# A change to a kernel

A Trainium2 kernel in raw Bass. Each change is traced through the code before it is run; then its result is given, and at the end why.

## The inputs

From the reference program:

~~~python
kernel_name = 'mk_conv_preact_d1_conv_nhwc384_r2_3da043'
_drawn_inputs = setup_inputs
def setup_inputs(seed: int=0):
    np.random.seed(seed)
    _w = jnp.asarray
    def _rec_inputs():
        import jax
        import jax.numpy as jnp
        _gk = jax.random.key(seed)
        x = 0.0001064 + 1 * jax.random.normal(jax.random.fold_in(_gk, 1), (2, 128, 128, 192), jnp.float32)
        return x
    x = _rec_inputs()
    def _L0_conv_setup():
        import jax, jax.numpy as jnp
        import numpy as np
        WINDOW = (1, 5, 20)
        FILL = 1.0
        def box_sum(x, axis, w):
            if w == 1:
                return x
            lo = w // 2
            hi = w - lo - 1
            xm = jnp.moveaxis(x, axis, -1)
            shp = xm.shape
            xr = xm.reshape(-1, 1, shp[-1])
            k = jnp.ones((1, 1, w), x.dtype)
            y = jax.lax.conv_general_dilated(xr, k, window_strides=(1,), padding=[(lo, hi)])
            return jnp.moveaxis(y.reshape(shp), -1, axis)
        key = jax.random.key(seed)
        x = jax.random.normal(key, (2, 128, 128, 192), dtype=jnp.float32)
        return {'x': x}
    _L0_conv_all = _L0_conv_setup()
    _L0_conv_in = {k: v for k, v in _L0_conv_all.items() if k in ()}
    del _L0_conv_all
    return {'x': x}
def setup_inputs(seed=0):
    import zlib
    import numpy as np
    out = dict(_drawn_inputs(seed))
    spreads = {}
    factors = {}
    for name, (base, spread) in spreads.items():
        noise = np.random.default_rng([zlib.crc32(name.encode()), seed]).standard_normal(out[name].shape)
        drawn = base * np.exp(spread * noise) if base else spread * noise
        out[name] = jnp.asarray(drawn.astype(out[name].dtype))
    for name, factor in factors.items():
        out[name] = (out[name] * factor).astype(out[name].dtype)
    return out
~~~

## The kernel

This version passes the check below.

~~~python
from contextlib import ExitStack
import concourse.bass as bass
from concourse import mybir
F32 = mybir.dt.float32
ALU = mybir.AluOpType
ACT = mybir.ActivationFunctionType
AX = mybir.AxisListType
BATCH, ROWS, W, C = 2, 128, 128, 192
GROUPS = 32
GC = C // GROUPS
W_WIN, C_WIN = 5, 20
W_LO = W_WIN // 2
C_LO = C_WIN // 2
C_HI = C_WIN - C_LO - 1
EPS = 1e-5
TINY = 1e-26
CA = 128
CB = C - CA
NA = CA + C_LO
B0 = CA - C_HI - 1
NB = C - B0
PAIR = 2
STEP = 8
PPS = STEP // PAIR
STEPS = ROWS // STEP
TOTAL = BATCH * STEPS
PCOLS = PAIR * C
TILES = PCOLS // 128
QUAD = 2
SLOTS = 24
HOME = (8, 0)
CHUNK = 32
CHUNKS = ROWS // CHUNK
SPC = CHUNK // STEP
STATS_STEPS = 3
SHARES = ((0, 11), (11, 22), (22, 32))
COEF_STEP = CHUNKS * STATS_STEPS
HALF_COUNT = CHUNK * GC // 2
TRIPLES = 2 * CHUNKS
def static(v):
    return isinstance(v, int)
def wait_count(eng, sem, count):
    if not static(count) or count > 0:
        eng.wait_ge(sem, count)
def window_ratio_kernel(nc, x, out):
    ctx = ExitStack()
    with ctx:
        sb = lambda name, shape: ctx.enter_context(nc.sbuf_tensor(name, shape, F32))
        ps = lambda name: ctx.enter_context(nc.psum_tensor(name, [128, 512], F32))
        sem = lambda name: ctx.enter_context(nc.semaphore(name))
        xs = sb("xs", [128, SLOTS * STEP, C])
        xc = [sb(f"xc{i}", [128, PPS, PCOLS]) for i in range(2)]
        xc2 = [sb(f"xc2_{i}", [128, PPS, PCOLS]) for i in range(2)]
        s2 = [sb(f"s2_{i}", [128, PCOLS]) for i in range(2)]
        u = [sb(f"u_{i}", [128, PCOLS]) for i in range(2)]
        r0 = [sb(f"r0_{i}", [128, PCOLS]) for i in range(2)]
        q = [sb(f"q_{i}", [128, PCOLS]) for i in range(2)]
        t1 = sb("t1", [128, PPS, PCOLS])
        t2 = sb("t2", [128, PPS, PCOLS])
        b5 = sb("b5", [128, W])
        b5d = sb("b5d", [128, W])
        b20a = sb("b20a", [128, NA])
        b20b = sb("b20b", [128, PAIR, NB])
        b20a_r = [sb(f"b20a_r{b}", [128, NA]) for b in range(BATCH)]
        b20b_r = [sb(f"b20b_r{b}", [128, PAIR, NB]) for b in range(BATCH)]
        mean_c = [sb(f"mean_c{b}", [128, C]) for b in range(BATCH)]
        averager = sb("averager", [128, 128])
        tiny_bias = sb("tiny_bias", [128, 1])
        triples = sb("triples", [128, GROUPS, TRIPLES, 3])
        dev = sb("dev", [128, GROUPS, TRIPLES])
        mean_sum = sb("mean_sum", [128, GROUPS])
        dev_sum = sb("dev_sum", [128, GROUPS])
        m2_sum = sb("m2_sum", [128, GROUPS])
        ssq_c = sb("ssq_c", [128, CA + 2 * CB])
        inv_var = sb("inv_var", [128, 2])
        S = [ps("S0"), ps("S1")]
        U = [ps("U0"), ps("U1")]
        D = [ps("D0"), ps("D1")]
        N = [ps("N0"), ps("N1")]
        mean_ps = D[0][:, PCOLS:PCOLS + GROUPS]
        var_ps = D[1][:, PCOLS:PCOLS + 2]
        loaded = [[sem(f"loaded{b}_{j}") for j in range(CHUNKS)] for b in range(BATCH)]
        consts_ready = sem("consts_ready")
        pool_own = sem("pool_own")
        dve_own = sem("dve_own")
        mean_sum_ready = sem("mean_sum_ready")
        mean_in_psum = sem("mean_in_psum")
        ssq_ready = sem("ssq_ready")
        var_in_psum = sem("var_in_psum")
        mean_ready = sem("mean_ready")
        b20_ready = sem("b20_ready")
        xc_ready = sem("xc_ready")
        xc2_ready = sem("xc2_ready")
        s_ready = sem("s_ready")
        u_ready = sem("u_ready")
        s2_ready = sem("s2_ready")
        us_ready = sem("us_ready")
        d_ready = sem("d_ready")
        n_ready = sem("n_ready")
        r0_ready = sem("r0_ready")
        q_ready = sem("q_ready")
        t1_ready = sem("t1_ready")
        t2_ready = sem("t2_ready")
        ratio_ready = sem("ratio_ready")
        out_ready = sem("out_ready")
        stored = [sem("stored0"), sem("stored1")]
        block = ctx.enter_context(nc.Block())
        def x_rows(step, b, first=0, count=STEP):
            at = (step - b * STEPS + HOME[b]) * STEP + first
            return xs[:, bass.ds(at, count), :]
        def dram_rows(t, b, step, count):
            return t[b, bass.ds((step - b * STEPS) * STEP, count * STEP), :, :].rearrange("h w c -> w h c")
        def load_second_half(sp, t):
            sp.wait_ge(stored[t % 2], 16 * (t // 2 + 1))
            at = (HOME[0] + t) * STEP
            sp.dma_start(xs[:, at:at + STEP, :], dram_rows(x, 1, STEPS + STEPS // 2 + t, 1))\
              .then_inc(loaded[1][CHUNKS // 2 + t // SPC], 16)
        @block.sync
        def _(sp):
            for j in range(CHUNKS):
                sp.dma_start(xs[:, (HOME[0] + j * SPC) * STEP:(HOME[0] + (j + 1) * SPC) * STEP, :],
                             dram_rows(x, 0, j * SPC, SPC)).then_inc(loaded[0][j], 16)
            for j in range(CHUNKS // 2):
                sp.dma_start(xs[:, (HOME[1] + j * SPC) * STEP:(HOME[1] + (j + 1) * SPC) * STEP, :],
                             dram_rows(x, 1, STEPS + j * SPC, SPC)).then_inc(loaded[1][j], 16)
            def store(t, b, parity):
                sp.wait_ge(out_ready, (PPS // QUAD) * (t + 1))
                sp.dma_start(dram_rows(out, b, t, 1), x_rows(t, b)).then_inc(stored[parity], 16)
            reused = STEPS // 2
            for t in range(reused):
                store(t, 0, t % 2)
                if t:
                    load_second_half(sp, t - 1)
            store(reused, 0, 0)
            load_second_half(sp, reused - 1)
            store(reused + 1, 0, 1)
            with sp.Fori(reused // 2 + 1, STEPS // 2) as i:
                store(2 * i, 0, 0)
                store(2 * i + 1, 0, 1)
            with sp.Fori(STEPS // 2, STEPS) as i:
                store(2 * i, 1, 0)
                store(2 * i + 1, 1, 1)
            for parity in range(2):
                sp.wait_ge(stored[parity], 16 * TOTAL // 2)
        def wait_loaded(eng, b, chunk):
            eng.wait_ge(loaded[b][chunk], 16 * SPC if b and chunk >= CHUNKS // 2 else 16)
        @block.gpsimd
        def _(pool):
            own = [0]
            def band(ap, conditions):
                nc.gpsimd.memset(ap, 1.0).then_inc(pool_own, 1)
                own[0] += 1
                for base, channel, pattern in conditions:
                    pool.wait_ge(pool_own, own[0])
                    nc.gpsimd.affine_select(out=ap, in_=ap, compare_op=ALU.is_ge, fill=0.0, base=base,
                                            pattern=pattern, channel_multiplier=channel)\
                      .then_inc(pool_own, 1)
                    own[0] += 1
            band(b5[:, :], [(W_LO, -1, [[1, W]]), (W_LO, 1, [[-1, W]])])
            band(b20a[:, :], [(C_HI, -1, [[1, NA]]), (C_LO, 1, [[-1, NA]])])
            band(b20b[:, :, :], [
                (B0 - CA + C_HI, -1, [[CB, PAIR], [1, NB]]), (CA - B0 + C_LO, 1, [[-CB, PAIR], [-1, NB]]),
                (0, 1, [[-CB, PAIR], [0, NB]]), (CB - 1, -1, [[CB, PAIR], [0, NB]])])
            pool.wait_ge(pool_own, own[0])
            nc.gpsimd.memset(averager[:, :], 1.0 / (TRIPLES * 128)).then_inc(consts_ready, 1)
            def centre(t, b, buf):
                wait_count(pool, s_ready, PPS * (t - 1))
                wait_count(pool, xc2_ready, t - 1)
                rows = x_rows(t, b).rearrange("p (n r) c -> p n r c", r=PAIR)
                for c0, c1 in ((0, CA), (CA, C)):
                    to = xc[buf][:, :, PAIR * c0:PAIR * c1].rearrange("p n (r c) -> p n r c", r=PAIR)
                    mean = mean_c[b][:, c0:c1].unsqueeze(1).unsqueeze(1).to_broadcast([128, PPS, PAIR, c1 - c0])
                    last = nc.gpsimd.tensor_tensor(to, rows[:, :, :, c0:c1], mean, ALU.subtract)
                last.then_inc(xc_ready, 1)
            for b in range(BATCH):
                for j in range(CHUNKS):
                    wait_loaded(pool, b, j)
                pool.wait_ge(mean_ready, b + 1)
                if b == 0:
                    centre(0, b, 0)
                    centre(1, b, 1)
                with pool.Fori(b * STEPS // 2 + (b == 0), (b + 1) * STEPS // 2) as i:
                    centre(2 * i, b, 0)
                    centre(2 * i + 1, b, 1)
        @block.scalar
        def _(act):
            def square_xc(t, buf):
                act.wait_ge(xc_ready, t + 1)
                wait_count(act, u_ready, PPS * (t - 1))
                nc.scalar.activation(xc2[buf][:, :, :], xc[buf][:, :, :], ACT.Square).then_inc(xc2_ready, 1)
            def first_stage(n, k):
                act.wait_ge(s_ready, n + 1)
                wait_count(act, n_ready, n - 1)
                nc.scalar.activation(s2[k % 2][:, :], S[k % 2][:, 0:PCOLS], ACT.Square).then_inc(s2_ready, 1)
                act.wait_ge(u_ready, n + 1)
                wait_count(act, d_ready, n - 1)
                nc.scalar.activation(u[k % 2][:, :], U[k % 2][:, 0:PCOLS], ACT.Copy).then_inc(us_ready, 1)
            def invert(n, k):
                act.wait_ge(d_ready, n + 1)
                wait_count(act, q_ready, n - 1)
                nc.scalar.activation(r0[k % 2][:, :], D[k % 2][:, 0:PCOLS], ACT.Abs_reciprocal_sqrt,
                                     bias=tiny_bias[:, 0:1]).then_inc(r0_ready, 1)
                act.wait_ge(r0_ready, n + 1)
                wait_count(act, t2_ready, n - 1)
                nc.scalar.activation(q[k % 2][:, :], r0[k % 2][:, :], ACT.Square).then_inc(q_ready, 1)
            def two_steps(i, last=False):
                for k in range(2 * PPS):
                    n = 2 * PPS * i + k
                    if not (last and k == 2 * PPS - 1):
                        first_stage(n + 1, k + 1)
                    invert(n, k)
                    if k % PPS == 1 and not (last and k > PPS):
                        square_xc(2 * i + k // PPS + 1, (k // PPS + 1) % 2)
            act.wait_ge(consts_ready, 2)
            square_xc(0, 0)
            first_stage(0, 0)
            two_steps(0)
            with act.Fori(1, TOTAL // 2 - 1) as i:
                two_steps(i)
            two_steps(TOTAL // 2 - 1, last=True)
        @block.tensor
        def _(pe):
            def first_stage(n, t, k):
                pair, buf = k % PPS, (k // PPS) % 2
                tiles = lambda a: [a[buf][:, pair, 128 * j:128 * (j + 1)] for j in range(TILES)]
                if k % PPS == 0:
                    pe.wait_ge(xc_ready, t + 1)
                wait_count(pe, s2_ready, n - 1)
                for j, tile in enumerate(tiles(xc)):
                    mm = nc.tensor.matmul(S[k % 2][:, 128 * j:128 * (j + 1)], tile, b5[:, :], start=True, stop=True)
                mm.then_inc(s_ready, 1)
                if k % PPS == 0:
                    pe.wait_ge(xc2_ready, t + 1)
                wait_count(pe, us_ready, n - 1)
                for j, tile in enumerate(tiles(xc2)):
                    mm = nc.tensor.matmul(U[k % 2][:, 128 * j:128 * (j + 1)], tile, b5d[:, :], start=True, stop=True)
                mm.then_inc(u_ready, 1)
            def box20(bank, data, b):
                o = bank[:, 0:PCOLS].rearrange("p (r c) -> p r c", r=PAIR)
                nc.tensor.matmul(o[:, 0, 0:NA], data[:, 0:128], b20a_r[b][:, :], start=True, stop=False,
                                 skip_group_check=True)
                nc.tensor.matmul(o[:, 1, 0:NA], data[:, 128:256], b20a_r[b][:, :], start=False, stop=False,
                                 skip_group_check=True)
                return nc.tensor.matmul(o[:, :, B0:C], data[:, 256:384], b20b_r[b][:, :, :], start=False, stop=True,
                                        skip_group_check=True)
            def second_stage(n, k, b, extra=None):
                pe.wait_ge(us_ready, n + 1)
                wait_count(pe, t1_ready, n - 1)
                mm = box20(D[k % 2], u[k % 2], b)
                if extra is not None:
                    mm = extra()
                mm.then_inc(d_ready, 1)
                pe.wait_ge(s2_ready, n + 1)
                wait_count(pe, t2_ready, n - 1)
                box20(N[k % 2], s2[k % 2], b).then_inc(n_ready, 1)
            def average_means(b):
                pe.wait_ge(mean_sum_ready, b + 1)
                return nc.tensor.matmul(mean_ps, averager[:, :], mean_sum[:, :], start=True, stop=True)
            def average_squares(b):
                pe.wait_ge(ssq_ready, b + 1)
                nc.tensor.matmul(var_ps[:, 0:1], ssq_c[:, 0:CA], averager[:, 0:1], start=True, stop=True)
                return nc.tensor.matmul(var_ps[:, 1:2], ssq_c[:, CA:CA + 2 * CB], averager[:, 0:1],
                                        start=True, stop=True)
            def two_steps(i, b, last=False, extras=None):
                for k in range(2 * PPS):
                    n = 2 * PPS * i + k
                    if not (last and k == 2 * PPS - 1):
                        first_stage(n + 1, 2 * i + (k + 1) // PPS, k + 1)
                    second_stage(n, k, b, (extras or {}).get(k))
            pe.wait_ge(consts_ready, 2)
            average_means(0).then_inc(mean_in_psum, 1)
            average_squares(0).then_inc(var_in_psum, 1)
            first_stage(0, 0, 0)
            pe.wait_ge(b20_ready, 1)
            two_steps(0, 0)
            with pe.Fori(1, COEF_STEP // 2) as i:
                two_steps(i, 0)
            two_steps(COEF_STEP // 2, 0, extras={0: lambda: average_means(1), 7: lambda: average_squares(1)})
            two_steps(COEF_STEP // 2 + 1, 0)
            pe.wait_ge(b20_ready, 2)
            with pe.Fori(STEPS // 2, TOTAL // 2 - 1) as i:
                two_steps(i, 1)
            two_steps(TOTAL // 2 - 1, 1, last=True)
        @block.vector
        def _(dve):
            own = [0]
            def link(ins):
                own[0] += 1
                ins.then_inc(dve_own, 1)
                dve.wait_ge(dve_own, own[0])
            def measure(b, chunk, g0, g1):
                for g in range(g0, g1):
                    rows = xs[:, bass.ds((HOME[b] + SPC * chunk) * STEP, CHUNK), g * GC:(g + 1) * GC]
                    to = triples[:, g, bass.ds(2 * chunk, 2), :].rearrange("p a b -> p (a b)")
                    last = nc.vector.bn_stats(to, rows)
                return last
            def sum_means():
                nc.vector.tensor_reduce(mean_sum[:, :], triples[:, :, :, 1], AX.X, ALU.add).then_inc(mean_sum_ready, 1)
            def spread_mean(b):
                mean_g = mean_ps.unsqueeze(2)
                nc.vector.tensor_copy(mean_c[b][:, :].rearrange("p (g c) -> p g c", g=GROUPS),
                                      mean_g.to_broadcast([128, GROUPS, GC])).then_inc(mean_ready, 1)
                link(nc.vector.tensor_tensor(dev[:, :, :], triples[:, :, :, 1],
                                             mean_g.to_broadcast([128, GROUPS, TRIPLES]), ALU.subtract))
            def sum_squares():
                link(nc.vector.tensor_tensor(dev[:, :, :], dev[:, :, :], dev[:, :, :], ALU.mult))
                link(nc.vector.tensor_reduce(dev_sum[:, :], dev[:, :, :], AX.X, ALU.add))
                link(nc.vector.tensor_reduce(m2_sum[:, :], triples[:, :, :, 2], AX.X, ALU.add))
                link(nc.vector.scalar_tensor_tensor(m2_sum[:, :], dev_sum[:, :], float(HALF_COUNT), m2_sum[:, :],
                                                    ALU.mult, ALU.add))
                link(nc.vector.tensor_copy(ssq_c[:, 0:C].rearrange("p (g c) -> p g c", g=GROUPS),
                                           m2_sum[:, :].unsqueeze(2).to_broadcast([128, GROUPS, GC])))
                nc.vector.tensor_copy(ssq_c[:, C:C + CB], ssq_c[:, CA:C]).then_inc(ssq_ready, 1)
            def fold_variance(b):
                link(nc.vector.tensor_scalar(inv_var[:, :], var_ps, 1.0 / HALF_COUNT, EPS, ALU.mult, ALU.add))
                link(nc.vector.reciprocal(inv_var[:, :], inv_var[:, :]))
                nc.vector.tensor_scalar(b20a_r[b][:, :], b20a[:, :], inv_var[:, 0:1], None, ALU.mult)
                nc.vector.tensor_scalar(b20b_r[b][:, :, :], b20b[:, :, :], inv_var[:, 1:2], None, ALU.mult)\
                  .then_inc(b20_ready, 1)
            def quotient(n, k):
                dve.wait_ge(q_ready, n + 1)
                nc.vector.scalar_tensor_tensor(t1[:, k, :], D[k % 2][:, 0:PCOLS], -TINY, q[k % 2][:, :],
                                               ALU.add, ALU.mult).then_inc(t1_ready, 1)
                dve.wait_ge(n_ready, n + 1)
                nc.vector.scalar_tensor_tensor(t2[:, k, :], N[k % 2][:, 0:PCOLS], TINY, q[k % 2][:, :],
                                               ALU.add, ALU.mult).then_inc(t2_ready, 1)
            def finish(t, n, k, b):
                f = lambda a: a[:, k - QUAD + 1:k + 1, :].rearrange("p a b -> p (a b)")
                rows = x_rows(t, b, PAIR * (k - QUAD + 1), PAIR * QUAD).rearrange("p a b -> p (a b)")
                dve.wait_ge(t2_ready, n + 1)
                nc.vector.scalar_tensor_tensor(f(t1), f(t1), 2.0, f(t2), ALU.add, ALU.mult)\
                  .then_inc(ratio_ready, 1)
                dve.wait_ge(ratio_ready, (PPS // QUAD) * t + k // QUAD + 1)
                nc.vector.scalar_tensor_tensor(rows, f(t1), 1.0, rows, ALU.min, ALU.add).then_inc(out_ready, 1)
            def step(t, b, before=None):
                for k in range(PPS):
                    n = PPS * t + k
                    if before and k in before:
                        before[k]()
                    quotient(n, k)
                    if k % QUAD == QUAD - 1:
                        finish(t, n, k, b)
            nc.vector.memset(tiny_bias[:, :], -TINY)
            dve.wait_ge(consts_ready, 1)
            link(nc.vector.tensor_scalar(b5d[:, :], b5[:, :], -float(W_WIN), None, ALU.mult))
            for e in range(W_LO):
                for w in (e, W - 1 - e):
                    last = nc.vector.tensor_scalar(b5d[:, w:w + 1], b5[:, w:w + 1], -float(W_LO + 1 + e), None,
                                                   ALU.mult)
            last.then_inc(consts_ready, 1)
            for j in range(CHUNKS):
                wait_loaded(dve, 0, j)
                last = measure(0, j, 0, GROUPS)
            link(last)
            sum_means()
            dve.wait_ge(mean_in_psum, 1)
            spread_mean(0)
            sum_squares()
            dve.wait_ge(var_in_psum, 1)
            fold_variance(0)
            for j in range(CHUNKS):
                wait_loaded(dve, 1, j)
                for s, (g0, g1) in enumerate(SHARES):
                    step(STATS_STEPS * j + s, 0)
                    last = measure(1, j, g0, g1)
            link(last)
            sum_means()
            def take_mean():
                dve.wait_ge(q_ready, PPS * COEF_STEP + 1)
                spread_mean(1)
            step(COEF_STEP, 0, before={0: take_mean})
            sum_squares()
            def take_variance():
                dve.wait_ge(q_ready, PPS * (COEF_STEP + 2))
                fold_variance(1)
            step(COEF_STEP + 1, 0, before={PPS - 1: take_variance})
            with dve.Fori(COEF_STEP + 2, STEPS) as t:
                step(t, 0)
            with dve.Fori(STEPS, TOTAL) as t:
                step(t, 1)
def kernel(x):
    import numpy as np
    import concourse.bacc as bacc
    from concourse.bass_utils import run_bass_kernel_spmd
    nc = bacc.Bacc("TRN2", target_bir_lowering=False, num_devices=1)
    x = np.ascontiguousarray(x)
    x_dram = nc.dram_tensor("x", x.shape, F32, kind="ExternalInput").ap()
    out_dram = nc.dram_tensor("out", x.shape, F32, kind="ExternalOutput").ap()
    window_ratio_kernel(nc, x_dram, out_dram)
    r = run_bass_kernel_spmd(nc, [{"x": x}], core_ids=[0])
    return r.results[0]["out"]
~~~

## The check

Each version is built for the chip and then run in the instruction-level simulator with its race detector on. The run must end, and the outputs must be finite and agree with the reference within bounds. A version can fail by a data race, a semaphore race, a deadlock, NaN or inf, wrong values, a read of memory that it has not written, or a refusal by the build. The simulator fills memory that was never written with NaN and refuses most reads of bytes that still belong to an earlier tile. The race detector takes semaphore waits and drains, with what follows from them, as order. Queue order serves between TensorE's matmuls and transposes, except in the row-tile case below; on another engine it does not order a compute instruction's write after an earlier compute instruction's read, whatever the distance. It also counts as data races, when nothing orders them, two engines on one PSUM bank and 32-partition quadrant, reads included; two matmuls from different row tiles of one tiling mode into one bank and quadrant; and two Pool instructions in which different Q7 cores both read or both write the same 16 partitions, the cores being counted from each operand's start partition. A wait on an engine's compute instruction covers its earlier compute instructions. Most reads of SBUF or PSUM bytes last written under another tensor's name are refused, padding included.

## Change 1, to the kernel above

~~~diff
--- before.py
+++ after.py
@@ -32,11 +32,15 @@
 CHUNK = 32
 CHUNKS = ROWS // CHUNK
 SPC = CHUNK // STEP
-STATS_STEPS = 3
-SHARES = ((0, 11), (11, 22), (22, 32))
-COEF_STEP = CHUNKS * STATS_STEPS
+STATS_FROM = 5
+STATS_STEPS = 2
+COEF_STEP = STEPS - 2
+MEAN_PAIR, VAR_PAIR = 0, 5
 HALF_COUNT = CHUNK * GC // 2
 TRIPLES = 2 * CHUNKS
+RAW = STEPS // 2
+LOADS = 8
+LOAD_STEPS = STEPS // LOADS
 def static(v):
     return isinstance(v, int)
 def wait_count(eng, sem, count):
@@ -65,6 +69,9 @@
         b20b_r = [sb(f"b20b_r{b}", [128, PAIR, NB]) for b in range(BATCH)]
         mean_c = [sb(f"mean_c{b}", [128, C]) for b in range(BATCH)]
         averager = sb("averager", [128, 128])
+        c1_row = sb("c1_row", [128, W])
+        c1_mean = sb("c1_mean", [128, PCOLS])
+        mean_tiles = sb("mean_tiles", [128, CA + 2 * CB])
         tiny_bias = sb("tiny_bias", [128, 1])
         triples = sb("triples", [128, GROUPS, TRIPLES, 3])
         dev = sb("dev", [128, GROUPS, TRIPLES])
@@ -79,7 +86,15 @@
         N = [ps("N0"), ps("N1")]
         mean_ps = D[0][:, PCOLS:PCOLS + GROUPS]
         var_ps = D[1][:, PCOLS:PCOLS + 2]
-        loaded = [[sem(f"loaded{b}_{j}") for j in range(CHUNKS)] for b in range(BATCH)]
+        mean_tiles_ps = D[1][:, PCOLS + 2:PCOLS + 4]
+        loaded0 = [sem(f"loaded0_{j}") for j in range(LOADS)]
+        loaded1 = [sem(f"loaded1_{j}") for j in range(CHUNKS)]
+        raw_copied = sem("raw_copied")
+        raw_kept = sem("raw_kept")
+        mean_tiles_ready = sem("mean_tiles_ready")
+        mean_tiles_in_psum = sem("mean_tiles_in_psum")
+        c1_mean_ready = sem("c1_mean_ready")
+        raw_centred = sem("raw_centred")
         consts_ready = sem("consts_ready")
         pool_own = sem("pool_own")
         dve_own = sem("dve_own")
@@ -99,6 +114,7 @@
         n_ready = sem("n_ready")
         r0_ready = sem("r0_ready")
         q_ready = sem("q_ready")
+        measured = sem("measured")
         t1_ready = sem("t1_ready")
         t2_ready = sem("t2_ready")
         ratio_ready = sem("ratio_ready")
@@ -110,31 +126,41 @@
             return xs[:, bass.ds(at, count), :]
         def dram_rows(t, b, step, count):
             return t[b, bass.ds((step - b * STEPS) * STEP, count * STEP), :, :].rearrange("h w c -> w h c")
-        def load_second_half(sp, t):
-            sp.wait_ge(stored[t % 2], 16 * (t // 2 + 1))
-            at = (HOME[0] + t) * STEP
-            sp.dma_start(xs[:, at:at + STEP, :], dram_rows(x, 1, STEPS + STEPS // 2 + t, 1))\
-              .then_inc(loaded[1][CHUNKS // 2 + t // SPC], 16)
+        def tiles_of(rows, c0, c1):
+            return rows.rearrange("p (n r) c -> p n r c", r=PAIR)[:, :, :, c0:c1]
+        def raw_box(n, count=1):
+            flat = xs[:, 0:RAW * STEP, :].rearrange("p r c -> p (r c)")
+            return flat[:, bass.ds(n * PCOLS, count * PCOLS)]
+        def centre(eng, ops, t, b, buf):
+            wait_count(eng, s_ready, PPS * (t - 1))
+            wait_count(eng, xc2_ready, t - 1)
+            for c0, c1 in ((0, CA), (CA, C)):
+                to = xc[buf][:, :, PAIR * c0:PAIR * c1].rearrange("p n (r c) -> p n r c", r=PAIR)
+                mean = mean_c[b][:, c0:c1].unsqueeze(1).unsqueeze(1).to_broadcast([128, PPS, PAIR, c1 - c0])
+                last = ops.tensor_tensor(to, tiles_of(x_rows(t, b), c0, c1), mean, ALU.subtract)
+            last.then_inc(xc_ready, 1)
         @block.sync
         def _(sp):
-            for j in range(CHUNKS):
-                sp.dma_start(xs[:, (HOME[0] + j * SPC) * STEP:(HOME[0] + (j + 1) * SPC) * STEP, :],
-                             dram_rows(x, 0, j * SPC, SPC)).then_inc(loaded[0][j], 16)
-            for j in range(CHUNKS // 2):
-                sp.dma_start(xs[:, (HOME[1] + j * SPC) * STEP:(HOME[1] + (j + 1) * SPC) * STEP, :],
-                             dram_rows(x, 1, STEPS + j * SPC, SPC)).then_inc(loaded[1][j], 16)
+            for j in range(LOADS):
+                at = (HOME[0] + j * LOAD_STEPS) * STEP
+                sp.dma_start(xs[:, at:at + LOAD_STEPS * STEP, :],
+                             dram_rows(x, 0, j * LOAD_STEPS, LOAD_STEPS)).then_inc(loaded0[j], 16)
             def store(t, b, parity):
                 sp.wait_ge(out_ready, (PPS // QUAD) * (t + 1))
                 sp.dma_start(dram_rows(out, b, t, 1), x_rows(t, b)).then_inc(stored[parity], 16)
-            reused = STEPS // 2
-            for t in range(reused):
+            def load1(t):
+                at = (HOME[1] + t) * STEP
+                sp.dma_start(xs[:, at:at + STEP, :], dram_rows(x, 1, STEPS + t, 1)).then_inc(loaded1[t // SPC], 16)
+            for t in range(RAW + 1):
                 store(t, 0, t % 2)
+                if t < RAW:
+                    sp.wait_ge(s2_ready, PPS * (t + 1))
+                    load1(t)
                 if t:
-                    load_second_half(sp, t - 1)
-            store(reused, 0, 0)
-            load_second_half(sp, reused - 1)
-            store(reused + 1, 0, 1)
-            with sp.Fori(reused // 2 + 1, STEPS // 2) as i:
+                    sp.wait_ge(stored[(t - 1) % 2], 16 * ((t - 1) // 2 + 1))
+                    load1(RAW + t - 1)
+            store(RAW + 1, 0, 1)
+            with sp.Fori(RAW // 2 + 1, STEPS // 2) as i:
                 store(2 * i, 0, 0)
                 store(2 * i + 1, 0, 1)
             with sp.Fori(STEPS // 2, STEPS) as i:
@@ -142,8 +168,8 @@
                 store(2 * i + 1, 1, 1)
             for parity in range(2):
                 sp.wait_ge(stored[parity], 16 * TOTAL // 2)
-        def wait_loaded(eng, b, chunk):
-            eng.wait_ge(loaded[b][chunk], 16 * SPC if b and chunk >= CHUNKS // 2 else 16)
+        def wait_loaded1(eng, chunk):
+            eng.wait_ge(loaded1[chunk], 16 * SPC)
         @block.gpsimd
         def _(pool):
             own = [0]
@@ -163,78 +189,118 @@
                 (0, 1, [[-CB, PAIR], [0, NB]]), (CB - 1, -1, [[CB, PAIR], [0, NB]])])
             pool.wait_ge(pool_own, own[0])
             nc.gpsimd.memset(averager[:, :], 1.0 / (TRIPLES * 128)).then_inc(consts_ready, 1)
-            def centre(t, b, buf):
+            def copy_raw(t, buf):
                 wait_count(pool, s_ready, PPS * (t - 1))
-                wait_count(pool, xc2_ready, t - 1)
-                rows = x_rows(t, b).rearrange("p (n r) c -> p n r c", r=PAIR)
                 for c0, c1 in ((0, CA), (CA, C)):
                     to = xc[buf][:, :, PAIR * c0:PAIR * c1].rearrange("p n (r c) -> p n r c", r=PAIR)
-                    mean = mean_c[b][:, c0:c1].unsqueeze(1).unsqueeze(1).to_broadcast([128, PPS, PAIR, c1 - c0])
-                    last = nc.gpsimd.tensor_tensor(to, rows[:, :, :, c0:c1], mean, ALU.subtract)
-                last.then_inc(xc_ready, 1)
-            for b in range(BATCH):
-                for j in range(CHUNKS):
-                    wait_loaded(pool, b, j)
-                pool.wait_ge(mean_ready, b + 1)
-                if b == 0:
-                    centre(0, b, 0)
-                    centre(1, b, 1)
-                with pool.Fori(b * STEPS // 2 + (b == 0), (b + 1) * STEPS // 2) as i:
-                    centre(2 * i, b, 0)
-                    centre(2 * i + 1, b, 1)
+                    last = nc.gpsimd.tensor_copy(to, tiles_of(x_rows(t, 0), c0, c1))
+                last.then_inc(raw_copied, 1)
+            def centre_raw(t):
+                box = raw_box(PPS * t, PPS).rearrange("p (n w) -> p n w", n=PPS)
+                nc.gpsimd.tensor_tensor(box, box, c1_mean[:, :].unsqueeze(1).to_broadcast([128, PPS, PCOLS]),
+                                        ALU.subtract).then_inc(raw_centred, 1)
+            for t in range(RAW):
+                if t % LOAD_STEPS == 0:
+                    pool.wait_ge(loaded0[t // LOAD_STEPS], 16)
+                copy_raw(t, t % 2)
+            for j in range(RAW // LOAD_STEPS, LOADS):
+                pool.wait_ge(loaded0[j], 16)
+            pool.wait_ge(c1_mean_ready, 1)
+            pool.wait_ge(raw_kept, PPS * RAW)
+            pool.wait_ge(s_ready, PPS * RAW)
+            centre_raw(0)
+            pool.wait_ge(mean_ready, 1)
+            centre(pool, nc.gpsimd, 1, 0, 1)
+            centre_raw(1)
+            with pool.Fori(1, RAW // 2) as i:
+                for buf in range(2):
+                    centre(pool, nc.gpsimd, 2 * i + buf, 0, buf)
+                    centre_raw(2 * i + buf)
+            with pool.Fori(RAW // 2, STEPS // 2) as i:
+                for buf in range(2):
+                    centre(pool, nc.gpsimd, 2 * i + buf, 0, buf)
+            for j in range(CHUNKS):
+                wait_loaded1(pool, j)
+            pool.wait_ge(mean_ready, 2)
+            with pool.Fori(STEPS // 2, STEPS) as i:
+                for buf in range(2):
+                    centre(pool, nc.gpsimd, 2 * i + buf, 1, buf)
         @block.scalar
         def _(act):
             def square_xc(t, buf):
                 act.wait_ge(xc_ready, t + 1)
                 wait_count(act, u_ready, PPS * (t - 1))
                 nc.scalar.activation(xc2[buf][:, :, :], xc[buf][:, :, :], ACT.Square).then_inc(xc2_ready, 1)
-            def first_stage(n, k):
-                act.wait_ge(s_ready, n + 1)
+            def first_stage(n, t, k, raw):
+                if raw:
+                    act.wait_ge(raw_centred, t + 1)
+                    source = raw_box(n)
+                else:
+                    act.wait_ge(s_ready, n + 1)
+                    source = S[k % 2][:, 0:PCOLS]
                 wait_count(act, n_ready, n - 1)
-                nc.scalar.activation(s2[k % 2][:, :], S[k % 2][:, 0:PCOLS], ACT.Square).then_inc(s2_ready, 1)
+                nc.scalar.activation(s2[k % 2][:, :], source, ACT.Square).then_inc(s2_ready, 1)
                 act.wait_ge(u_ready, n + 1)
                 wait_count(act, d_ready, n - 1)
                 nc.scalar.activation(u[k % 2][:, :], U[k % 2][:, 0:PCOLS], ACT.Copy).then_inc(us_ready, 1)
-            def invert(n, k):
+            def take_root(n, k):
                 act.wait_ge(d_ready, n + 1)
                 wait_count(act, q_ready, n - 1)
                 nc.scalar.activation(r0[k % 2][:, :], D[k % 2][:, 0:PCOLS], ACT.Abs_reciprocal_sqrt,
                                      bias=tiny_bias[:, 0:1]).then_inc(r0_ready, 1)
+            def square_root(n, k):
                 act.wait_ge(r0_ready, n + 1)
                 wait_count(act, t2_ready, n - 1)
                 nc.scalar.activation(q[k % 2][:, :], r0[k % 2][:, :], ACT.Square).then_inc(q_ready, 1)
-            def two_steps(i, last=False):
+            def square_xc(t, pair, buf):
+                if pair == 0:
+                    act.wait_ge(xc_ready, t + 1)
+                    wait_count(act, u_ready, PPS * (t - 1))
+                ins = nc.scalar.activation(xc2[buf][:, pair, :], xc[buf][:, pair, :], ACT.Square)
+                if pair == PPS - 1:
+                    ins.then_inc(xc2_ready, 1)
+            def two_steps(i, raw=False, to_raw=False, last=False):
                 for k in range(2 * PPS):
                     n = 2 * PPS * i + k
-                    if not (last and k == 2 * PPS - 1):
-                        first_stage(n + 1, k + 1)
-                    invert(n, k)
-                    if k % PPS == 1 and not (last and k > PPS):
-                        square_xc(2 * i + k // PPS + 1, (k // PPS + 1) % 2)
+                    end = k == 2 * PPS - 1
+                    if not (last and end):
+                        first_stage(n + 1, 2 * i + (k + 1) // PPS, k + 1, to_raw if end else raw)
+                    take_root(n, k)
+                    if not (last and k >= PPS):
+                        square_xc(2 * i + k // PPS + 1, k % PPS, (k // PPS + 1) % 2)
+                    square_root(n, k)
             act.wait_ge(consts_ready, 2)
-            square_xc(0, 0)
-            first_stage(0, 0)
-            two_steps(0)
-            with act.Fori(1, TOTAL // 2 - 1) as i:
+            for n in range(PPS * RAW):
+                act.wait_ge(s_ready, n + 1)
+                nc.scalar.activation(raw_box(n), S[n % 2][:, 0:PCOLS], ACT.Copy).then_inc(raw_kept, 1)
+            for pair in range(PPS):
+                square_xc(0, pair, 0)
+            first_stage(0, 0, 0, True)
+            two_steps(0, True, True)
+            with act.Fori(1, RAW // 2 - 1) as i:
+                two_steps(i, True, True)
+            two_steps(RAW // 2 - 1, True, False)
+            with act.Fori(RAW // 2, TOTAL // 2 - 1) as i:
                 two_steps(i)
             two_steps(TOTAL // 2 - 1, last=True)
         @block.tensor
         def _(pe):
-            def first_stage(n, t, k):
-                pair, buf = k % PPS, (k // PPS) % 2
-                tiles = lambda a: [a[buf][:, pair, 128 * j:128 * (j + 1)] for j in range(TILES)]
-                if k % PPS == 0:
-                    pe.wait_ge(xc_ready, t + 1)
-                wait_count(pe, s2_ready, n - 1)
-                for j, tile in enumerate(tiles(xc)):
-                    mm = nc.tensor.matmul(S[k % 2][:, 128 * j:128 * (j + 1)], tile, b5[:, :], start=True, stop=True)
-                mm.then_inc(s_ready, 1)
+            def box5(bank, data, k, weights):
+                for j in range(TILES):
+                    tile = data[(k // PPS) % 2][:, k % PPS, 128 * j:128 * (j + 1)]
+                    mm = nc.tensor.matmul(bank[k % 2][:, 128 * j:128 * (j + 1)], tile, weights[:, :],
+                                          start=True, stop=True)
+                return mm
+            def first_stage(n, t, k, raw):
+                if not raw:
+                    if k % PPS == 0:
+                        pe.wait_ge(xc_ready, t + 1)
+                    wait_count(pe, s2_ready, n - 1)
+                    box5(S, xc, k, b5).then_inc(s_ready, 1)
                 if k % PPS == 0:
                     pe.wait_ge(xc2_ready, t + 1)
                 wait_count(pe, us_ready, n - 1)
-                for j, tile in enumerate(tiles(xc2)):
-                    mm = nc.tensor.matmul(U[k % 2][:, 128 * j:128 * (j + 1)], tile, b5d[:, :], start=True, stop=True)
-                mm.then_inc(u_ready, 1)
+                box5(U, xc2, k, b5d).then_inc(u_ready, 1)
             def box20(bank, data, b):
                 o = bank[:, 0:PCOLS].rearrange("p (r c) -> p r c", r=PAIR)
                 nc.tensor.matmul(o[:, 0, 0:NA], data[:, 0:128], b20a_r[b][:, :], start=True, stop=False,
@@ -256,27 +322,42 @@
             def average_means(b):
                 pe.wait_ge(mean_sum_ready, b + 1)
                 return nc.tensor.matmul(mean_ps, averager[:, :], mean_sum[:, :], start=True, stop=True)
+            def average_tiles(to, data):
+                for j in range(2):
+                    mm = nc.tensor.matmul(to[:, j:j + 1], data[:, 128 * j:128 * (j + 1)], averager[:, 0:1],
+                                          start=True, stop=True)
+                return mm
             def average_squares(b):
                 pe.wait_ge(ssq_ready, b + 1)
-                nc.tensor.matmul(var_ps[:, 0:1], ssq_c[:, 0:CA], averager[:, 0:1], start=True, stop=True)
-                return nc.tensor.matmul(var_ps[:, 1:2], ssq_c[:, CA:CA + 2 * CB], averager[:, 0:1],
-                                        start=True, stop=True)
-            def two_steps(i, b, last=False, extras=None):
+                return average_tiles(var_ps, ssq_c)
+            def two_steps(i, b, raw=False, to_raw=False, last=False, extras=None):
                 for k in range(2 * PPS):
                     n = 2 * PPS * i + k
-                    if not (last and k == 2 * PPS - 1):
-                        first_stage(n + 1, 2 * i + (k + 1) // PPS, k + 1)
+                    end = k == 2 * PPS - 1
+                    if not (last and end):
+                        first_stage(n + 1, 2 * i + (k + 1) // PPS, k + 1, to_raw if end else raw)
                     second_stage(n, k, b, (extras or {}).get(k))
             pe.wait_ge(consts_ready, 2)
+            for t in range(RAW):
+                pe.wait_ge(raw_copied, t + 1)
+                for pair in range(PPS):
+                    wait_count(pe, raw_kept, PPS * t + pair - 1)
+                    box5(S, xc, PPS * t + pair, b5).then_inc(s_ready, 1)
             average_means(0).then_inc(mean_in_psum, 1)
+            pe.wait_ge(mean_tiles_ready, 1)
+            average_tiles(mean_tiles_ps, mean_tiles).then_inc(mean_tiles_in_psum, 1)
             average_squares(0).then_inc(var_in_psum, 1)
-            first_stage(0, 0, 0)
+            first_stage(0, 0, 0, True)
             pe.wait_ge(b20_ready, 1)
-            two_steps(0, 0)
-            with pe.Fori(1, COEF_STEP // 2) as i:
+            two_steps(0, 0, True, True)
+            with pe.Fori(1, RAW // 2 - 1) as i:
+                two_steps(i, 0, True, True)
+            pe.wait_ge(raw_kept, PPS * RAW)
+            two_steps(RAW // 2 - 1, 0, True, False)
+            with pe.Fori(RAW // 2, COEF_STEP // 2) as i:
                 two_steps(i, 0)
-            two_steps(COEF_STEP // 2, 0, extras={0: lambda: average_means(1), 7: lambda: average_squares(1)})
-            two_steps(COEF_STEP // 2 + 1, 0)
+            two_steps(COEF_STEP // 2, 0, extras={MEAN_PAIR: lambda: average_means(1),
+                                                 VAR_PAIR: lambda: average_squares(1)})
             pe.wait_ge(b20_ready, 2)
             with pe.Fori(STEPS // 2, TOTAL // 2 - 1) as i:
                 two_steps(i, 1)
@@ -288,11 +369,12 @@
                 own[0] += 1
                 ins.then_inc(dve_own, 1)
                 dve.wait_ge(dve_own, own[0])
-            def measure(b, chunk, g0, g1):
-                for g in range(g0, g1):
-                    rows = xs[:, bass.ds((HOME[b] + SPC * chunk) * STEP, CHUNK), g * GC:(g + 1) * GC]
-                    to = triples[:, g, bass.ds(2 * chunk, 2), :].rearrange("p a b -> p (a b)")
-                    last = nc.vector.bn_stats(to, rows)
+            def measure(b, chunk, g0, count):
+                at = (HOME[b] + SPC * chunk) * STEP
+                for g in range(count):
+                    rows = xs[:, at:at + CHUNK, bass.ds((g0 + g) * GC, GC)]
+                    to = triples[:, bass.ds(g0 + g, 1), 2 * chunk:2 * chunk + 2, :]
+                    last = nc.vector.bn_stats(to.rearrange("p g a b -> p (g a b)"), rows)
                 return last
             def sum_means():
                 nc.vector.tensor_reduce(mean_sum[:, :], triples[:, :, :, 1], AX.X, ALU.add).then_inc(mean_sum_ready, 1)
@@ -340,42 +422,63 @@
                     quotient(n, k)
                     if k % QUAD == QUAD - 1:
                         finish(t, n, k, b)
+            def sum_and_spread_tiles():
+                dve.wait_ge(mean_sum_ready, 1)
+                link(nc.vector.tensor_copy(mean_tiles[:, 0:C].rearrange("p (g c) -> p g c", g=GROUPS),
+                                           mean_sum[:, :].unsqueeze(2).to_broadcast([128, GROUPS, GC])))
+                nc.vector.tensor_copy(mean_tiles[:, C:C + CB], mean_tiles[:, CA:C]).then_inc(mean_tiles_ready, 1)
+            def spread_c1_mean():
+                dve.wait_ge(mean_tiles_in_psum, 1)
+                for j in range(TILES):
+                    col = mean_tiles_ps[:, j // 2:j // 2 + 1]
+                    last = nc.vector.tensor_scalar(c1_mean[:, 128 * j:128 * (j + 1)], c1_row[:, :], col, None,
+                                                   ALU.mult)
+                last.then_inc(c1_mean_ready, 1)
             nc.vector.memset(tiny_bias[:, :], -TINY)
-            dve.wait_ge(consts_ready, 1)
-            link(nc.vector.tensor_scalar(b5d[:, :], b5[:, :], -float(W_WIN), None, ALU.mult))
+            link(nc.vector.memset(c1_row[:, :], float(W_WIN)))
             for e in range(W_LO):
                 for w in (e, W - 1 - e):
-                    last = nc.vector.tensor_scalar(b5d[:, w:w + 1], b5[:, w:w + 1], -float(W_LO + 1 + e), None,
-                                                   ALU.mult)
-            last.then_inc(consts_ready, 1)
+                    last = nc.vector.memset(c1_row[:, w:w + 1], float(W_LO + 1 + e))
+            link(last)
+            dve.wait_ge(consts_ready, 1)
+            nc.vector.scalar_tensor_tensor(b5d[:, :], b5[:, :], -1.0, c1_row[:, :], ALU.mult, ALU.mult)\
+              .then_inc(consts_ready, 1)
             for j in range(CHUNKS):
-                wait_loaded(dve, 0, j)
+                for load in range(j * LOADS // CHUNKS, (j + 1) * LOADS // CHUNKS):
+                    dve.wait_ge(loaded0[load], 16)
                 last = measure(0, j, 0, GROUPS)
             link(last)
             sum_means()
+            sum_and_spread_tiles()
             dve.wait_ge(mean_in_psum, 1)
             spread_mean(0)
+            dve.wait_ge(mean_ready, 1)
+            dve.wait_ge(s_ready, PPS * RAW)
+            centre(dve, nc.vector, 0, 0, 0)
+            spread_c1_mean()
             sum_squares()
             dve.wait_ge(var_in_psum, 1)
             fold_variance(0)
-            for j in range(CHUNKS):
-                wait_loaded(dve, 1, j)
-                for s, (g0, g1) in enumerate(SHARES):
-                    step(STATS_STEPS * j + s, 0)
-                    last = measure(1, j, g0, g1)
-            link(last)
+            with dve.Fori(0, STATS_FROM) as t:
+                step(t, 0)
+            share = GROUPS // STATS_STEPS
+            for turn, chunk in enumerate((0, 2, 1, 3)):
+                with dve.Fori(0, STATS_STEPS) as s:
+                    step(STATS_FROM + STATS_STEPS * turn + s, 0)
+                    wait_loaded1(dve, chunk)
+                    measure(1, chunk, share * s, share).then_inc(measured, 1)
+            dve.wait_ge(measured, CHUNKS * STATS_STEPS)
             sum_means()
+            with dve.Fori(STATS_FROM + CHUNKS * STATS_STEPS, COEF_STEP) as t:
+                step(t, 0)
             def take_mean():
-                dve.wait_ge(q_ready, PPS * COEF_STEP + 1)
+                dve.wait_ge(q_ready, PPS * COEF_STEP + MEAN_PAIR + 1)
                 spread_mean(1)
-            step(COEF_STEP, 0, before={0: take_mean})
-            sum_squares()
             def take_variance():
-                dve.wait_ge(q_ready, PPS * (COEF_STEP + 2))
+                dve.wait_ge(q_ready, PPS * COEF_STEP + VAR_PAIR + 1)
                 fold_variance(1)
-            step(COEF_STEP + 1, 0, before={PPS - 1: take_variance})
-            with dve.Fori(COEF_STEP + 2, STEPS) as t:
-                step(t, 0)
+            step(COEF_STEP, 0, before={0: take_mean, 1: sum_squares})
+            step(COEF_STEP + 1, 0, before={VAR_PAIR - PPS: take_variance})
             with dve.Fori(STEPS, TOTAL) as t:
                 step(t, 1)
 def kernel(x):
~~~

### Trace

1. Hunks in order.
   - Constants: STATS_FROM=5, STATS_STEPS=2, COEF_STEP=14, RAW=8, LOADS=8, LOAD_STEPS=2.
   - Buffers: `c1_row`, `c1_mean`, `mean_tiles` in SBUF; `mean_tiles_ps` at D[1] columns 386:388.
   - Semaphores: `loaded0` (8), `loaded1` (4), `raw_copied`, `raw_kept`, `mean_tiles_ready`, `mean_tiles_in_psum`, `c1_mean_ready`, `raw_centred`, `measured`.
   - Helpers: `raw_box` (xs slots 0..7) and `centre`, now shared by Pool and DVE.
   - sync: eight batch 0 loads; batch 1 loads go between the stores.
   - gpsimd: raw copies, then `centre_raw` alternating with `centre`.
   - scalar: raw S kept in xs; `square_xc` cut into one instruction per pair, with `xc2_ready` raised only at pair 3.
   - tensor: raw box sums first; raw steps skip S; extras at pairs 0 and 5.
   - vector: c1 constants, centre(0), `measure` inside loops, moved statistics.

2. Space. The large tensors are xs 147456 B, xc and xc2 24576, s2/u/r0/q 12288, t1/t2 12288. The small old ones are b5/b5d 1024, the b20 set 3432, mean_c 1536, averager 512, triples 3072, dev 1024, three sums 384, ssq_c 1024, inv_var and tiny_bias 12. That is 208628 B. The new 512+1536+1024 gives 211700 B; rounding rows to 32 B adds about 172, so 211872. Against about 208 KiB it fits.

3. Constants. `b5d = b5 * -1 * c1_row` with c1_row = 3,4,5,…,5,4,3 equals the old values. The memsets are linked before the column writes and before the read. `consts_ready` gets 1 from Pool, and DVE waits for that before adding its own.

4. Raw prologue. Pool's `copy_raw(t)` waits `s_ready >= 4(t-1)`, so xc[t%2] is free. PE waits `raw_copied` and `raw_kept >= n-1`, so bank S[n%2] has been read by ACT. ACT waits `s_ready >= n+1` and writes box n; 32 boxes of 384 fill 12288 elements, exactly slots 0..7. No DMA targets those slots yet. This part runs to s_ready=32, raw_kept=32.

5. Mean tiles. Column 0 holds channels 0..127, column 1 the doubled upper 64; `j // 2` maps the tiles to columns 0,0,1, matching (r=0), (r=1), (both r). The pointer scalar lies in PSUM. The Trainium skill's PSUM page says pointer scalars do not count against the single PSUM tensor input, and the other input is SBUF. PE's later write to D[1] waits `ssq_ready`, raised after `spread_c1_mean` on DVE.

6. Can Pool's increment of `xc_ready` stand in for the DVE one? Pool reaches centre(1) only after `pool.wait_ge(c1_mean_ready, 1)`. DVE raises that after centre(0), and the wait covers earlier DVE instructions. The order of the increments is therefore fixed.

7. ACT start of the main part. Four calls `square_xc(0, pair, 0)` wait `xc_ready >= 1` and raise `xc2_ready` once, at pair 3: value 1. `first_stage(0, 0, 0, True)` waits raw_centred 1 (Pool's centre_raw(0)) and u_ready 1. PE's first_stage(0) waits xc2_ready 1, so it supplies that. The pair proceeds.

8. ACT `two_steps(0, True, True)`, trip k=0 (n=0): first_stage(1) waits u_ready 2. PE's first_stage(1) has k=1, so no xc2 wait, only us_ready 0. `take_root(0)` waits d_ready 1, reachable after b20_ready. Then `square_xc(1, 0, 1)` waits xc_ready 2, from Pool's centre(1); no increment follows, pair 0. Trips k=1 and k=2 square pairs 1 and 2, again without an increment. xc2_ready stays 1, u_ready reaches 4.

9. Trip k=3 (n=3). The order is `first_stage(n + 1, …)`, then `take_root`, then `square_xc(2 * i + k // PPS + 1, k % PPS, …)`. So ACT first enters first_stage(4, t=1, 4, True).
   - `act.wait_ge(raw_centred, 2)`: Pool's centre_raw(1) needs nothing further from ACT; met.
   - `wait_count(act, n_ready, 3)`: pairs 0..2 through the second stage. PE second_stage(2) comes before PE's first_stage(4), and DVE is not blocked; met.
   - `act.wait_ge(u_ready, 5)`: needs PE's U box for n=4.

10. Who supplies u_ready=5? PE two_steps k=3 calls first_stage(4, 1, 4, True). There k % PPS == 0, hence `pe.wait_ge(xc2_ready, t + 1)` = 2, placed before `box5(U, xc2, k, b5d).then_inc(u_ready, 1)`. Who raises xc2_ready to 2? Only `if pair == PPS - 1: ins.then_inc(xc2_ready, 1)` for t=1, pair 3. That is ACT's square in trip k=3, queued after ACT's own wait for u_ready 5. ACT waits for PE and PE waits for ACT.

11. Could another definition or increment break the cycle? The two-argument `square_xc` is overridden by the later three-argument one, and every call passes three arguments. No other engine raises xc2_ready or u_ready. The old code squared a whole step at `k % PPS == 1`, two trips before PE needed it; that slack is gone. The ACT stream is in order, so the square cannot move ahead of the blocked wait. The cycle holds on every schedule.

12. Remaining places. DVE would stop in `quotient` for n=3: take_root(3) comes after the blocked first_stage(4), so q_ready never reaches 4. SP would stop at `out_ready >= 2` for the first store, since only one finish is done.
   - Batch 1 loads to slot t wait `s2_ready >= 4(t+1)`, after the raw boxes are read; loads 8..15 wait the matching `stored` count.
   - `loaded1` waits ask for all 64.
   - Chunk order 0,2,1,3 asks only for loads whose stores precede it.
   - `take_mean` waits q_ready 57 and `take_variance` 62, matching extras at n=56 and n=61; PE reuses those banks only after t1_ready 57 and 62.
   - None of these adds an earlier fault.

13. Weighing. The order checks up to trip k=3 close, and space fits with about 1.1 KB left. The certain fault is the ACT/PE cycle on u_ready=5 and xc2_ready=2 at the first step boundary, before any output is stored. The forecast is a hang.

Verdict before the run: it deadlocks (chance of passing: 3 in 100).

### Result

The version deadlocked.

~~~text
DeadlockException: Deadlock detected!
simulate(): machine quiescent with 8 timeline(s) still parked — deadlock:
  Core 0: ACT waits for PE, PE waits for ACT.
  The program has branches, so an instruction said to be still to come may never run.
  Core 0: ACT is stuck at I-583 (EventSemaphore, just before kernel.py:245): u_ready (Sem130) is 4 and must be >= 5. PE I-1387 (Matmult, kernel.py:291) would add 1, but comes 3 instructions after I-1384, where PE is stuck; 51 more instructions would add to it.
  Core 0: PE is stuck at I-1384 (EventSemaphore, just before kernel.py:291): xc2_ready (Sem128) is 1 and must be >= 2. ACT I-588 (Activation, kernel.py:259) would add 1, but comes 4 instructions after I-583, where ACT is stuck; 8 more instructions would add to it.
  Core 0: SP is stuck at I-61 (DMACopy, kernel.py:150): out_ready (Sem141) is 1 and must be >= 2. DVE I-2596 (TensorScalarPtr, kernel.py:416) adds 1 on each pass of its loop, and DVE is stuck in that loop at I-2606; 17 more instructions would add to it.
  Core 0: DVE is stuck at I-2606 (TensorScalarPtr, kernel.py:404): q_ready (Sem136) is 3 and must be >= 4. ACT I-591 (Activation, kernel.py:254) would add 1, but comes 6 instructions after I-583, where ACT is stuck; 36 more instructions would add to it.
  Core 0: PL is stuck at I-4249 (FusedRegOps, just before kernel.py:140): xc2_ready (Sem128) is 1 and must be >= 2. ACT I-588 (Activation, kernel.py:259) would add 1, but comes 4 instructions after I-583, where ACT is stuck; 8
~~~

## Trying a fix

Steps 9 to 11 found this: ACT I-583 needs `u_ready` 5 but has 4, and PE I-1384 needs `xc2_ready` 2 but has 1, raised by ACT I-588. The repair must put pair 3's square before `first_stage(n + 1, …)`; moving the call covers every step boundary.

~~~diff
--- before.py
+++ after.py
@@ -264,9 +264,9 @@
                     n = 2 * PPS * i + k
                     end = k == 2 * PPS - 1
+                    if not (last and k >= PPS):
+                        square_xc(2 * i + k // PPS + 1, k % PPS, (k // PPS + 1) % 2)
                     if not (last and end):
                         first_stage(n + 1, 2 * i + (k + 1) // PPS, k + 1, to_raw if end else raw)
                     take_root(n, k)
-                    if not (last and k >= PPS):
-                        square_xc(2 * i + k // PPS + 1, k % PPS, (k // PPS + 1) % 2)
                     square_root(n, k)
             act.wait_ge(consts_ready, 2)
~~~

ACT now raises `xc2_ready` to 2 before it waits for `u_ready` 5. The new risk is pair 0: its waits for `xc_ready` t + 1 and `u_ready` 4(t - 1) come earlier. Pool needs only older squares and box sums for them, and for step 16 `mean_ready` 2, given during step 14. Counts and space stay the same. A fault hidden behind the early deadlock, in the looped statistics or the handover to batch 1, remains possible, but none shows in the code. Chance of passing: 86 in 100.

The patched version passed the check.

The run confirms that the patched version builds, ends and agrees with the reference; it was not run on a chip. The patch cures the fault and keeps the per-pair squares. It gives up the square that stood between `take_root` and `square_root`; moving pair 3 alone would also do. "Must" is too strict: that square need only come before the `u_ready` wait inside ACT's `first_stage`, not before the whole call. "Pool needs only older squares and box sums" is false: `centre(1)` also waits for `c1_mean_ready`, `raw_kept` and `mean_ready` 1, and step 16 for `loaded1`.

## Why change 1 failed

The rule comes from the code. Each engine runs its own stream in order, and a wait is met only if the increment it needs does not sit behind a wait that depends on it. Before the change, one square per step, at `k % PPS == 1`, kept that order.

A chip would hang too. The same waits stand in the instruction streams, and the Trainium skill's page on hangs names unsatisfiable semaphore waits as a cause.

The trace in hindsight. The forecast of a hang was right. Steps 9 and 10 decided it, and both hold.

Step 12 predicted the DVE stall in `quotient` and the SP stall before the first store, and both appear in the message. The build went through, which agrees with step 2 that the space fits. The later places in step 12 were not reached in the failing run. The patched version leaves them as they are and passes.

To carry over. When work that raises a semaphore once per group is split over several loop trips, find the trip of its last part. Check that this increment comes before any wait on the same engine that another engine can meet only after seeing it, especially at the first group boundary.
